# A change to a kernel

A Trainium2 kernel in raw Bass. Each change is traced through the code before it is run; then its result is given, and at the end why.

## The inputs

From the reference program:

~~~python
kernel_name = 'mk_decoder_postln_d1_seqx_r8_706f54'
~~~

The reference program's inputs, by name, type and shape:

~~~text
x: float32 [4, 512, 128]
ctx_1024: float32 [4, 77, 128]
L0_attn_W_in: float32 [642, 128]
L0_attn_conv_w: float32 [384, 1, 4]
L0_attn_conv_b: float32 [384]
L0_attn_A_log: float32 [2]
L0_attn_dt_bias: float32 [2]
L0_attn_D_skip: float32 [2]
L0_attn_W_out: float32 [128, 256]
L0_xattn_Wq: float32 [128, 128]
L0_xattn_bq: float32 [128]
L0_xattn_Wk: float32 [128, 128]
L0_xattn_bk: float32 [128]
L0_xattn_Wv: float32 [128, 128]
L0_xattn_bv: float32 [128]
L0_xattn_Wo: float32 [128, 128]
L0_xattn_bo: float32 [128]
L0_ffn_router_w: float32 [8, 128]
L0_ffn_w1: float32 [8, 256, 128]
L0_ffn_v1: float32 [8, 256, 128]
L0_ffn_w2: float32 [8, 256, 128]
~~~

## The kernel

This version passes the check below. Parts that the changes do not touch are left out, as marked.

~~~python
from contextlib import ExitStack
import numpy as np
import concourse.bass as bass
from concourse import mybir
F32 = mybir.dt.float32
F32R = mybir.dt.float32r
U32 = mybir.dt.uint32
ALU = mybir.AluOpType
ACT = mybir.ActivationFunctionType
AX = mybir.AxisListType
P = 128
NB, L, D = 4, 512, 128
NT = L // P
NS = 64
NC = 3
TAPS = 4
NH = 2
HA, DH, G, J = 16, 8, 4, 4
S = 77
E, FC = 8, 2
U = E * FC
EPS = 1e-5
UNDERFLOW = -110.0
LOG_TERMS = 8
SCALE = float(DH) ** -0.5
CW, CB, ALOG, DTB, DSK, BQ, BK, BV = 0, 12, 15, 17, 19, 21, 25, 29
NSMALL = 30
IDENT, TRI, LAST, ONES, MQ, MK, KEEP, IND, SELC, IOTA = 0, 128, 256, 384, 512, 513, 514, 515, 531, 539
NCST = 547
WZ, WX, WDT = 0, 256, 640
# ... lines 31 to 48 left out
def decoder_kernel(nc, x_feat, x_tok, ctx_feat, small, cst, bo_row, w_in, w_out, wq, wk, wv, wo,
                   router, w1, v1, w2, out):
    with ExitStack() as ctx:
        def sb(name, shape, dt=F32):
            return ctx.enter_context(nc.sbuf_tensor(name, shape, dt))
        def sem(name):
            return ctx.enter_context(nc.semaphore(name))
        xfH = sb("xfH", [P, NB * L], F32R)
        xfL = sb("xfL", [P, NB * L], F32R)
        sm = sb("sm", [P, NSMALL])
        con = sb("con", [P, NCST])
        bo = sb("bo", [P, D])
        winH = sb("winH", [P, 640], F32R)
        winL = sb("winL", [P, 640], F32R)
# ... lines 63 to 71 left out
        ident = con[:, IDENT:IDENT + P]
# ... lines 73 to 76 left out
        sel = sb("sel", [P, HA + E], F32R)
# ... lines 78 to 84 left out
        kst = sb("kst", [P, HA, S], F32R)
# ... lines 86 to 88 left out
        raw = sb("raw", [P, NC, TAPS - 1 + L])
        acc = sb("acc", [P, NC, L])
        xs = sb("xs", [P, NC, L])
        gz = sb("gz", [P, NH, L])
# ... lines 93 to 95 left out
        res = [sb(f"res{k}", [P, NT, D]) for k in range(3)]
        bst = sb("bst", [P, 3, NT, 6])
        mv = sb("mv", [P, 3, NT, 2])
        rstd = sb("rstd", [P, 3, 2, NT])
# ... lines 100 to 102 left out
        qst = sb("qst", [P, G, L], F32R)
# ... lines 104 to 106 left out
        mt = sb("mt", [P, L], F32R)
        pr = sb("pr", [P, 2, J, L])
        rsum = sb("rsum", [P, L])
        att = sb("att", [P, L])
        x2 = sb("x2", [P, NB, NT, D])
        x2H = sb("x2H", [P, L], F32R)
        x2L = sb("x2L", [P, L], F32R)
        lg = sb("lg", [P, 6, NT, E])
# ... lines 115 to 117 left out
        topf = sb("topf", [P, NT, 8])
        stage = sb("stage", [P, 8, L])
        mt_u, mt_h, ye = stage[:, 0:2, :], stage[:, 2:5, :], stage[:, 5:7, :]
        xf = x2[:, :, :, :].rearrange("p b t d -> p (b t d)")
        win = gz[:, :, :].rearrange("p h l -> p (h l)")[:, 0:642]
        wqk = dd
        wkH, wkL, cxH, cxL = qst[:, 0, :], qst[:, 1, :], qst[:, 2, 0:NB * S], qst[:, 3, 0:NB * S]
# ... lines 125 to 137 left out
        F = [ctx.enter_context(nc.psum_tensor(f"front{i}", [P, 512], F32)) for i in range(4)]
        M = [ctx.enter_context(nc.psum_tensor(f"moe{i}", [P, 512], F32)) for i in range(3)]
        Y = ctx.enter_context(nc.psum_tensor("moe_y", [P, 512], F32))
        ld_x, ld_tok, ld_late, ld_ctx, ld_w, ld_c, ld_moe = (sem(n) for n in (
            "ld_x", "ld_tok", "ld_late", "ld_ctx", "ld_w", "ld_c", "ld_moe"))
        c_low, stored = sem("c_low"), sem("stored")
# ... lines 144 to 146 left out
            "keyS", "key_in", "val_p", "val_in", "zero", "sel", "moeH", "moeL", "half")}
        counts = dict(
            proj=5, csb=2, xtT=2, btT=1, gdot=1, upd=2, ydot=2, wout_d=1, x1T=1, qdot=4, tsc=16,
            mT=1, ksc=8, pv=4, wo_d=1, x2T=1, logit=1, ab=2 * U, w2d=U,
            raw_c=3, tap0=3, tanh_c=3, tanh_z=2, ecs_r=2, dec=2, xtok_r=2, x1h=1, q32_r=4, mt_r=1,
            prob=8, attb_r=1, x2h=1, x2c_r=1, lexp=1, tanh_m=U, ye_r=E,
            conv=9, xs_r=3, gz_r=2, dd_r=8, bw_r=6, gm_r=1, m_r=8, s_r=6, y1_r=2,
            res0=1, res1=1, stat0=4, stat1=4, stat2=4, mv0=4, mv1=4, mv2=4,
            norm0=4, norm1=4, norm2=4, x1l=1, qh_r=4, qst_r=4, tmax=16, msplit=3,
# ... lines 156 to 159 left out
        done = {n: sem(n) for n in counts}
        def reach(eng, name, b, k, alone=False):
            if k <= 0:
                return
            v = counts[name] * b + k
            if not isinstance(v, int):
                if alone:
                    v = eng.to_reg(v)
                    eng.wait_ge(ld_c, 32)
                eng.wait_ge(done[name], v)
            elif v > 0:
                eng.wait_ge(done[name], v)
        def row(b):
            return bass.ds(b * L, L)
        block = ctx.enter_context(nc.Block())
        LAST_TAP = (2, 0, 1)
        AT_CONV, AT_SCAN, AT_GATE, AT_NORM1, AT_QUERY, AT_MAX, AT_SCORE, AT_SUM, AT_NORM2 = (
            range(0, 4), range(4, 6), range(6, 7), range(7, 9), range(9, 10), range(10, 12),
            range(12, 13), range(13, 15), range(15, 16))
        @block.sync
        def _(sp):
            sp.dma_start(win, w_in).then_inc(ld_w, 16)
            sp.dma_start(con[:, :], cst).then_inc(ld_c, 16)
            sp.dma_start(sm[:, :], small).then_inc(ld_c, 16)
            sp.dma_start(xf, x_feat).then_inc(ld_x, 16)
            sp.dma_start(cx, ctx_feat).then_inc(ld_ctx, 16)
            sp.dma_start(wqk[:, 1, :], wk).then_inc(ld_ctx, 16)
            sp.dma_start(wqk[:, 0, :], wq).then_inc(ld_ctx, 16)
            sp.dma_start(wvs[:, :], wv).then_inc(ld_ctx, 16)
            sp.dma_start(wout[:, :, :], w_out).then_inc(ld_late, 16)
            sp.dma_start(bo[:, :], bo_row).then_inc(ld_late, 16)
            sp.dma_start(wos[:, :], wo).then_inc(ld_late, 16)
            sp.dma_start(wr[:, :], router).then_inc(ld_late, 16)
            sp.dma_start(w1s[:, 0, :], w1).then_inc(ld_moe, 16)
            sp.dma_start(w1s[:, 1, :], v1).then_inc(ld_moe, 16)
            sp.dma_start(w2s[:, :, :], w2).then_inc(ld_moe, 16)
            def load_tokens(b):
                reach(sp, "res0", b - 1, 1)
                sp.dma_start(xt[:, :, :], x_tok[:, b, :, :]).then_inc(ld_tok, 16)
            def lower_c(b):
                reach(sp, "csd_r", b - 1, 2)
                reach(sp, "gdot", b - 1, 1)
                reach(sp, "xs_r", b, 1)
                sp.dma_start(clow[:, :], xs[NS:P, 2, :]).then_inc(c_low, 16)
            def store(b):
                reach(sp, "norm2", b, 4)
                sp.dma_start(out[:, b, :, :], x2[:, b, :, :]).then_inc(stored, 16)
            load_tokens(0)
            lower_c(0)
            with sp.Fori(1, NB) as b:
                load_tokens(b)
                lower_c(b)
                store(b - 1)
            store(NB - 1)
            sp.wait_ge(stored, 16 * NB)
        @block.tensor
        def _(pe):
            def split3(o, wH, wL, xH, xL, signal):
                pe.matmul(o, wH, xH, start=True, stop=False)
                pe.matmul(o, wH, xL, start=False, stop=False)
                pe.matmul(o, wL, xH, start=False, stop=True).then_inc(signal, 1)
            def setup():
                pe.wait_ge(ld_x, 16)
                pe.wait_ge(ld_w, 16)
                for t in range(NB * NT):
                    mm = pe.matmul(F[0][:, NH * t:NH * t + NH], xf[:, t * P:(t + 1) * P],
                                   win[:, WDT:WDT + NH], start=True, stop=True)
                mm.then_inc(su["dt_p"], 1)
                pe.wait_ge(ld_c, 32)
                pe.wait_ge(su["dta"], 2)
                pe.matmul(F[1][:, 0:NB * NT * NH], tri, dta[:, :], start=True, stop=True).then_inc(su["cs_p"], 1)
                pe.wait_ge(su["cs"], 1)
                pe.matmul(F[2][:, 0:NB * NT * NH].rearrange("p (b c) -> p b c", b=NB), last,
                          sc[:, :, 0, :], start=True, stop=True).then_inc(su["end_p"], 1)
                pe.wait_ge(su["high"], 6)
                pe.wait_ge(su["low"], 6)
                pe.wait_ge(su["end_d"], 1)
                pe.wait_ge(su["total"], 1)
                for g in range(G):
                    split3(F[g][:, 0:NB * S], wkH[:, g * P:(g + 1) * P], wkL[:, g * P:(g + 1) * P],
                           cxH, cxL, su["key_p"])
                for b in range(NB):
                    mm = pe.matmul(M[0][0:S, b * D:(b + 1) * D], cx[:, b * S:(b + 1) * S], wvs[:, :],
                                   start=True, stop=True)
                mm.then_inc(su["val_p"], 1)
            def unit(m, u):
                e, f = divmod(u, FC)
                for which in range(2):
                    k = 2 * u + which
                    if k >= 3:
                        reach(pe, "moe_u" if (k - 3) % 2 == 0 else "moe_h", m, (k - 3) // 2 + 1)
                    w = slice(u * P, (u + 1) * P)
                    split3(M[k % 3][:, :], w1H[:, which, w], w1L[:, which, w], x2H[:, :], x2L[:, :], done["ab"])
                if u >= 2:
                    down(m, u - 2)
# ... lines 255 to 264 left out
            def logits(b):
                reach(pe, "x2c_r", b, 1)
                for t in range(NT):
                    mm = pe.matmul(Y[:, t * E:(t + 1) * E], x2c[:, t * P:(t + 1) * P], wr[:, :],
                                   start=True, stop=True)
                mm.then_inc(done["logit"], 1)
                reach(pe, "x2h", b, 1)
                reach(pe, "x2l", b, 1)
            def experts_end(m):
                down(m, U - 2)
                down(m, U - 1)
            def units(m, which):
                if m is not None:
                    for u in which:
                        unit(m, u)
            def front(b, m):
                if m is not None:
                    logits(m)
                for i, col in enumerate((WX, WX + P, WX + 2 * P, WZ, WZ + P)):
                    if i == 4:
                        reach(pe, "tap0", b, 1)
                    split3(F[i % 4][:, :], winH[:, col:col + P], winL[:, col:col + P],
                           xfH[:, row(b)], xfL[:, row(b)], done["proj"])
                reach(pe, "scb_r", b, 1)
                for h in range(NH):
                    reach(pe, "tap0", b, 2 + h)
                    for c in range(NT):
                        col = scb[:, 0, NH * c + h:NH * c + h + 1]
                        mm = pe.matmul(F[1 + h][:, c * P:(c + 1) * P], col.to_broadcast([P, P]), ident,
# ... lines 294 to 296 left out
                for h in range(NH):
                    reach(pe, "xs_r", b, h + 2)
                    reach(pe, "gz_r", b, h + 1)
                    for c in range(NT):
                        mm = pe.transpose(F[(3, 0)[h]][:, c * P:(c + 1) * P], xs[:, h, c * P:(c + 1) * P], ident)
                    mm.then_inc(done["xtT"], 1)
                reach(pe, "dd_r", b, 4, alone=True)
                reach(pe, "ecs_r", b, 1, alone=True)
# ... lines 305 to 352 left out
                reach(pe, "copies", b, 4)
                for i in range(NT * G):
                    t, g = divmod(i, G)
                    if i == NT * G // 2:
                        units(m, AT_MAX[0:1])
                    if t == 0:
                        reach(pe, "qst_r", b, g + 1)
                    else:
                        reach(pe, "tmax", b, i - 3)
                    pe.matmul(F[g][:, 0:J * S], qst[:, g, t * P:(t + 1) * P],
                              kst[:, J * g:J * g + J, :].rearrange("p j s -> p (j s)"),
                              start=True, stop=True).then_inc(done["tsc"], 1)
                units(m, AT_MAX[1:])
                reach(pe, "msplit", b, 3)
                for t in range(NT):
                    mm = pe.transpose(F[0][0:2 * HA, t * P:(t + 1) * P],
                                      smHL[:, t, :, :].rearrange("p k h -> p (k h)"), ident)
                mm.then_inc(done["mT"], 1)
                reach(pe, "mt_r", b, 1)
                def scores(p):
                    reach(pe, "prob", b, p)
                    for i in range(2):
                        h = 2 * p + i
                        pe.matmul(F[i][0:S, :], kst[:, h, :], qst[:, h // J, :], start=True, stop=False)
                        mm = pe.matmul(F[i][0:S, :], sel[:, h:h + 1].to_broadcast([P, S]), mt[:, :], start=False, stop=True)
                    mm.then_inc(done["ksc"], 1)
                def values(g):
                    reach(pe, "prob", b, 2 * g + 2)
                    if g == 0:
                        reach(pe, "copies", b, 8)
                    for o, w in ((F[2], lambda h: vst[:, h, :]), (F[3], lambda h: ones[:, 32 * g:32 * g + 32])):
                        for j in range(J):
                            mm = pe.matmul(o[32 * j:32 * j + 32, :], w(J * g + j), pr[:, g % 2, j, :],
                                           start=(g == 0), stop=(g == G - 1))
                    mm.then_inc(done["pv"], 1)
                scores(0)
                for p in range(1, 8):
                    if p == 4:
                        units(m, AT_SCORE)
                    scores(p)
                    if p % 2 == 0:
                        values(p // 2 - 1)
                values(G - 1)
                units(m, AT_SUM)
                reach(pe, "attb_r", b, 1)
                for t in range(NT):
                    mm = pe.matmul(F[0][:, t * D:(t + 1) * D], att[:, t * P:(t + 1) * P], wos[:, :],
                                   start=True, stop=True)
                mm.then_inc(done["wo_d"], 1)
                units(m, AT_NORM2)
                if m is not None:
                    experts_end(m)
                reach(pe, "norm1", b, 4)
                for t in range(NT):
                    mm = pe.transpose(F[1][:, t * P:(t + 1) * P], res[1][:, t, :], ident)
                mm.then_inc(done["x2T"], 1)
            setup()
            pe.wait_ge(su["key32"], G)
            pe.wait_ge(ld_late, 64)
            pe.wait_ge(su["zero"], 5)
            pe.wait_ge(su["sel"], 1)
            front(0, None)
            pe.wait_ge(su["val_in"], 1)
            pe.wait_ge(su["moeH"], 2)
            pe.wait_ge(su["moeL"], 2)
            pe.wait_ge(ld_moe, 48)
            with pe.Fori(1, NB) as b:
                front(b, b - 1)
            logits(NB - 1)
            for u in range(U):
                unit(NB - 1, u)
            experts_end(NB - 1)
        @block.scalar
        def _(act):
# ... lines 427 to 456 left out
            def expert_out(m, e):
                reach(act, "w2d", m, FC * e + FC)
                reach(act, "yadd", m, e - 1)
                if e == 0:
                    reach(act, "lgv", m, 10)
                for t in range(NT):
                    i = act.mul(ye[:, e % 2, t * D:(t + 1) * D], Y[:, t * D:(t + 1) * D], lg[:, 5, t, e:e + 1])
                i.then_inc(done["ye_r"], 1)
            def unit(m, u):
                if u >= 4 and u % 2 == 0:
                    expert_out(m, u // 2 - 2)
                reach(act, "ab", m, 2 * u + 1)
                reach(act, "moe_h", m, u - 1)
                act.activation(mt_u[:, u % 2, :], M[2 * u % 3][:, :], ACT.Tanh).then_inc(done["tanh_m"], 1)
            def units(m, which):
                if m is not None:
                    for u in which:
                        unit(m, u)
            def experts_end(m):
                expert_out(m, E - 2)
                expert_out(m, E - 1)
            def router(m):
                reach(act, "lgv", m, 2)
                act.activation(lg[:, 1, :, :], lg[:, 0, :, :], ACT.Exp).then_inc(done["lexp"], 1)
            def front(b, m):
                for i in range(NC):
                    reach(act, "proj", b, i + 1)
                    reach(act, "conv", b - 1, 9)
                    act.activation(raw[:, i, TAPS - 1:], F[i][:, :], ACT.Copy).then_inc(done["raw_c"], 1)
                    reach(act, "xs_r", b - 1, 3)
                    act.activation(acc[:, i, :], F[i][:, :], ACT.Identity,
                                   bias=cwh[:, NC * TAPS + i:NC * TAPS + i + 1],
                                   scale=cwh[:, TAPS * i + 3:TAPS * i + 4]).then_inc(done["tap0"], 1)
                for h in range(NH):
                    reach(act, "proj", b, 4 + h)
                    reach(act, "gz_r", b - 1, 2)
                    act.activation(gz[:, h, :], F[(3, 0)[h]][:, :], ACT.Tanh).then_inc(done["tanh_z"], 1)
                for h in range(NH):
                    reach(act, "csb", b, h + 1)
                    reach(act, "csd_r", b - 1, 2)
                    act.activation(ecs[:, h, :], F[1 + h][0:NS, :], ACT.Exp).then_inc(done["ecs_r"], 1)
                units(m, AT_CONV[0:1])
                if m is not None:
                    router(m)
                for k, i in enumerate(LAST_TAP):
                    reach(act, "conv", b, 7 + k)
                    act.activation(xs[:, i, :], acc[:, i, :], ACT.Tanh).then_inc(done["tanh_c"], 1)
                units(m, AT_CONV[1:2])
                for h in range(NH):
                    reach(act, "dd_r", b, 4 * h + 4)
                    act.activation(dd[:, h, :], dd[:, h, :], ACT.Exp).then_inc(done["dec"], 1)
                units(m, AT_CONV[2:])
                for h in range(NH):
                    reach(act, "xtT", b, h + 1)
                    act.copy(raw[:, h, TAPS - 1:], F[(3, 0)[h]][:, :]).then_inc(done["xtok_r"], 1)
                units(m, AT_SCAN)
                units(m, AT_GATE)
                units(m, AT_NORM1)
                reach(act, "x1T", b, 1)
                act.activation(x1H[:, :], F[3][:, :], ACT.Copy).then_inc(done["x1h"], 1)
                for g in range(G):
                    reach(act, "qdot", b, g + 1)
# ... lines 519 to 522 left out
                units(m, AT_MAX)
                reach(act, "mT", b, 1)
                act.activation(mt[0:2 * HA, :], F[0][0:2 * HA, :], ACT.Copy).then_inc(done["mt_r"], 1)
                for p in range(8):
                    if p == 4:
                        units(m, AT_SCORE)
                    reach(act, "ksc", b, p + 1)
                    g, j = divmod(2 * p, J)
                    if g >= 2:
                        reach(act, "pv", b, g - 1)
                    for i in range(2):
                        a = act.activation(pr[0:S, g % 2, j + i, :], F[i][0:S, :], ACT.Exp, scale=SCALE)
                    a.then_inc(done["prob"], 1)
                units(m, AT_SUM)
                reach(act, "att_r", b, 1)
                act.activation(att[:, :], att[:, :], ACT.Identity, bias=sm[:, BV:BV + 1]).then_inc(done["attb_r"], 1)
                units(m, AT_NORM2)
                if m is not None:
                    experts_end(m)
                reach(act, "x2T", b, 1)
                act.copy(x2c[:, :], F[1][:, :]).then_inc(done["x2c_r"], 1)
                act.activation(x2H[:, :], F[1][:, :], ACT.Copy).then_inc(done["x2h"], 1)
            setup()
            setup_experts()
            front(0, None)
            with act.Fori(1, NB) as b:
                front(b, b - 1)
            router(NB - 1)
            for u in range(U):
                unit(NB - 1, u)
            experts_end(NB - 1)
        @block.vector
        def _(dve):
            def f32(ap):
                return ap.bitcast(F32)
# ... lines 558 to 630 left out
            def unit(m, u):
                a, k = M[2 * u % 3], M[(2 * u + 1) % 3]
                reach(dve, "tanh_m", m, u + 1)
                dve.scalar_tensor_tensor(mt_u[:, u % 2, :], mt_u[:, u % 2, :], 1.0, a[:, :],
                                         ALU.add, ALU.mult).then_inc(done["moe_u"], 1)
                reach(dve, "moe_u", m, u + 1)
                reach(dve, "ab", m, 2 * u + 2)
                reach(dve, "w2d", m, u - 2)
                dve.tensor_tensor(mt_h[:, u % 3, :], mt_u[:, u % 2, :], k[:, :], ALU.mult).then_inc(done["moe_h"], 1)
            def units(m, which):
                if m is not None:
                    for u in which:
                        unit(m, u)
            def statistics(k, b):
                if k == 2:
                    reach(dve, "yadd", b, E)
                else:
                    reach(dve, f"res{k}", b, 1)
                for t in range(NT):
                    dve.bn_stats(bst[:, k, t, :], res[k][:, t, :]).then_inc(done[f"stat{k}"], 1)
                for t in range(NT):
                    reach(dve, f"stat{k}", b, t + 1, alone=True)
                    dve.bn_aggr(mv[:, k, t, :], bst[:, k, t, :]).then_inc(done[f"mv{k}"], 1)
            def normalise(k, b, out):
                reach(dve, f"mv{k}", b, NT)
                reach(dve, f"rstd{k}", b, 1)
                for t in range(NT):
                    dve.tensor_scalar(out[:, t, :], res[k][:, t, :], mv[:, k, t, 0:1], rstd[:, k, 1, t:t + 1],
                                      ALU.subtract, ALU.mult).then_inc(done[f"norm{k}"], 1)
            def experts_end(m):
                statistics(2, m)
                normalise(2, m, x2[:, m, :, :])
            def front(b, m):
                if m is not None:
                    router_logits(m)
                for s, k in enumerate((2, 1, 0)):
                    if s == 2:
                        units(m, AT_CONV[0:1])
                    for i in range(NC) if s < 2 else LAST_TAP:
                        if s == 0:
                            reach(dve, "tap0", b, i + 1)
                        else:
                            reach(dve, "conv", b, NC * (s - 1) + i + 1)
                        dve.scalar_tensor_tensor(acc[:, i, :], raw[:, i, k:k + L], cwh[:, TAPS * i + k:TAPS * i + k + 1],
                                                 acc[:, i, :], ALU.mult, ALU.add).then_inc(done["conv"], 1)
                for h in range(NH):
                    reach(dve, "tanh_z", b, h + 1)
                    dve.scalar_tensor_tensor(gz[:, h, :], gz[:, h, :], 1.0, F[(3, 0)[h]][:, :],
                                             ALU.add, ALU.mult).then_inc(done["gz_r"], 1)
                units(m, AT_CONV[1:2])
                reach(dve, "scb_r", b, 1)
                for h in range(NH):
                    reach(dve, "csb", b, h + 1)
                    reach(dve, "ecs_r", b, h + 1)
                    for c in range(NT):
                        dve.tensor_scalar(dd[:, h, c * P:(c + 1) * P], F[1 + h][:, c * P:(c + 1) * P],
                                          scb[:, 0, NH * c + h:NH * c + h + 1], 0.0,
                                          ALU.subtract, ALU.min).then_inc(done["dd_r"], 1)
                if not isinstance(b, int):
                    dve.wait_ge(c_low, 16 * b)
                for k, i in enumerate(LAST_TAP):
                    reach(dve, "tanh_c", b, k + 1)
                    dve.scalar_tensor_tensor(xs[:, i, :], xs[:, i, :], 1.0, acc[:, i, :],
                                             ALU.add, ALU.mult).then_inc(done["xs_r"], 1)
                units(m, AT_CONV[2:3])
                if m is not None:
                    router(m)
                units(m, AT_CONV[3:])
                reach(dve, "btT", b, 1)
                for h in range(NH):
                    for c in range(NT - 1):
                        dve.tensor_scalar(bw[:, h, c, :], F[1][:, c * NS:(c + 1) * NS],
                                          scb[:, 2, NH * c + h:NH * c + h + 1], None, ALU.mult).then_inc(done["bw_r"], 1)
                reach(dve, "gdot", b, 1)
                dve.tensor_tensor(gm[:, :].rearrange("p (c q) -> p c q", c=NT),
# ... lines 706 to 747 left out
                units(m, AT_QUERY)
                for i in range(NT * G):
                    t, g = divmod(i, G)
                    if i == 3 * NT * G // 4:
                        units(m, AT_MAX[0:1])
                    reach(dve, "tsc", b, i + 1)
                    dve.tensor_reduce(smax[:, t, J * g:J * g + J], F[g][:, 0:J * S].rearrange("p (j s) -> p j s", j=J),
                                      AX.X, ALU.max).then_inc(done["tmax"], 1)
                reach(dve, "tmax", b, NT * G)
                dve.tensor_copy(smH[:, :, :], smax[:, :, :]).then_inc(done["msplit"], 1)
                reach(dve, "msplit", b, 1)
                dve.tensor_copy(smHL[:, :, 0, :], f32(smH[:, :, :])).then_inc(done["msplit"], 1)
                dve.tensor_tensor(smHL[:, :, 1, :], smax[:, :, :], f32(smH[:, :, :]), ALU.subtract).then_inc(done["msplit"], 1)
                units(m, AT_MAX[1:])
                units(m, AT_SCORE)
                reach(dve, "pv", b, G)
                dve.reciprocal(rsum[:, :], F[3][:, :]).then_inc(done["rs_r"], 1)
                units(m, AT_SUM)
                reach(dve, "rs_r", b, 1)
                dve.tensor_tensor(att[:, :], F[2][:, :], rsum[:, :], ALU.mult).then_inc(done["att_r"], 1)
                reach(dve, "wo_d", b, 1)
                reach(dve, "bo_r", b, 1)
                if m is not None:
                    reach(dve, "yadd", m, 1)
                dve.tensor_tensor(res[1][:, :, :], F[0][:, :].rearrange("p (t d) -> p t d", t=NT),
                                  x1bo[:, :, :], ALU.add).then_inc(done["res1"], 1)
                statistics(1, b)
                units(m, AT_NORM2)
                normalise(1, b, res[1])
                reach(dve, "x2h", b, 1)
                dve.tensor_tensor(x2L[:, :], F[1][:, :], f32(x2H[:, :]), ALU.subtract).then_inc(done["x2l"], 1)
                if m is not None:
                    experts_end(m)
            def per_expert(ap):
                return ap.unsqueeze(2).broadcast_to([P, NT, E])
            def router_logits(b):
                logits = Y[:, 0:NT * E].rearrange("p (t e) -> p t e", t=NT)
                reach(dve, "logit", b, 1)
                dve.tensor_reduce(lmx[:, 0, :], logits, AX.X, ALU.max).then_inc(done["lgv"], 1)
                reach(dve, "lgv", b, 1)
                dve.tensor_tensor(lg[:, 0, :, :], logits, per_expert(lmx[:, 0, :]), ALU.subtract).then_inc(done["lgv"], 1)
# ... lines 789 to 818 left out
            front(0, None)
            with dve.Fori(1, NB) as b:
                front(b, b - 1)
            router_logits(NB - 1)
            router(NB - 1)
            for u in range(U):
                unit(NB - 1, u)
            experts_end(NB - 1)
        @block.gpsimd
        def _(pool):
            def setup():
                pool.memset(half[:, :], -0.5).then_inc(su["half"], 1)
                pool.memset(raw[:, :, 0:TAPS - 1], 0.0).then_inc(su["zero"], 1)
                pool.memset(kst[:, :, :].bitcast(F32), 0.0).then_inc(su["zero"], 1)
                pool.memset(vst[:, :, :], 0.0).then_inc(su["zero"], 1)
                pool.memset(mt[:, :].bitcast(F32), 0.0).then_inc(su["zero"], 1)
                pool.wait_ge(su["zero"], 4)
                pool.memset(pr[64:P, :, :, :], 0.0).then_inc(su["zero"], 1)
                pool.wait_ge(su["zero"], 5)
                pool.wait_ge(ld_c, 32)
                pool.tensor_copy(sel[:, :], con[:, IND:IND + HA + E]).then_inc(su["sel"], 1)
            def setup_experts():
# ... lines 841 to 844 left out
                pool.wait_ge(su["moeH"], 2)
                pool.tensor_tensor(w1L[:, 1, :], w1s[:, 1, :], w1H[:, 1, :].bitcast(F32), ALU.subtract).then_inc(su["moeL"], 1)
            def expert_add(m, e):
                reach(pool, "yadd", m, e)
                reach(pool, "ye_r", m, e + 1)
                pool.tensor_tensor(res[2][:, :, :], ye[:, e % 2, :].rearrange("p (t d) -> p t d", t=NT),
                                   res[1 if e == 0 else 2][:, :, :], ALU.add).then_inc(done["yadd"], 1)
            def unit(m, u):
                if u >= 4 and u % 2 == 0:
                    expert_add(m, u // 2 - 2)
            def experts_end(m):
                expert_add(m, E - 2)
                expert_add(m, E - 1)
                deviation(2, m)
            def units(m, which):
                if m is not None:
                    for u in which:
                        unit(m, u)
            def deviation(k, b):
                reach(pool, f"mv{k}", b, NT, alone=True)
                pool.tensor_scalar(rstd[:, k, 0, :], mv[:, k, :, 1], EPS, None, ALU.add).then_inc(done[f"eps{k}"], 1)
                reach(pool, f"eps{k}", b, 1)
                pool.tensor_tensor(rstd[:, k, 1, :], rstd[:, k, 0, :], half[:, :], ALU.pow).then_inc(done[f"rstd{k}"], 1)
            def front(b, m):
                reach(pool, "wo_d", b - 1, 1)
                pool.tensor_copy(scb[:, :, :], sc[:, b, :, :]).then_inc(done["scb_r"], 1)
                if isinstance(b, int):
                    pool.wait_ge(su["key_in"], G)
# ... lines 873 to 898 left out
                units(m, AT_QUERY)
                units(m, AT_MAX)
                units(m, AT_SCORE)
                units(m, AT_SUM)
                deviation(1, b)
                units(m, AT_NORM2)
                if m is not None:
                    experts_end(m)
            setup()
            pool.wait_ge(su["end_w"], 1)
            pool.wait_ge(su["total"], 1)
            pool.wait_ge(ld_late, 64)
            setup_experts()
            front(0, None)
            with pool.Fori(1, NB) as b:
                front(b, b - 1)
            for u in range(U):
                unit(NB - 1, u)
            experts_end(NB - 1)
def kernel(**inputs):
# ... lines 919 to 955 left out
    args = {k: nc.dram_tensor(k, v.shape, mybir.dt.from_np(v.dtype), kind="ExternalInput").ap()
            for k, v in arrays.items()}
    out = nc.dram_tensor("out", (P, NB, NT, D), F32, kind="ExternalOutput").ap()
# ... lines 959 to 962 left out
~~~

## The check

Each version is built for the chip and then run in the instruction-level simulator with its race detector on. The run must end, and the outputs must be finite and agree with the reference within bounds. A version can fail by a data race, a semaphore race, a deadlock, NaN or inf, wrong values, a read of memory that it has not written, or a refusal by the build. The simulator fills memory that was never written with NaN and refuses most reads of bytes that still belong to an earlier tile. The race detector takes semaphore waits and drains, with what follows from them, as order. Queue order serves between TensorE's matmuls and transposes, except in the row-tile case below; on another engine it does not order a compute instruction's write after an earlier compute instruction's read, whatever the distance. It also counts as data races, when nothing orders them, two engines on one PSUM bank and 32-partition quadrant, reads included; two matmuls from different row tiles of one tiling mode into one bank and quadrant; and two Pool instructions in which different Q7 cores both read or both write the same 16 partitions, the cores being counted from each operand's start partition. A wait on an engine's compute instruction covers its earlier compute instructions. Most reads of SBUF or PSUM bytes last written under another tensor's name are refused, padding included.

## Change 1, to the kernel above

~~~diff
--- before.py
+++ after.py
@@ -53,6 +53,7 @@
             return ctx.enter_context(nc.sbuf_tensor(name, shape, dt))
         def sem(name):
             return ctx.enter_context(nc.semaphore(name))
+        xf = sb("xf", [P, NB * L])
         xfH = sb("xfH", [P, NB * L], F32R)
         xfL = sb("xfL", [P, NB * L], F32R)
         sm = sb("sm", [P, NSMALL])
@@ -108,7 +109,6 @@
         pr = sb("pr", [P, 2, J, L])
         rsum = sb("rsum", [P, L])
         att = sb("att", [P, L])
-        x2 = sb("x2", [P, NB, NT, D])
         x2H = sb("x2H", [P, L], F32R)
         x2L = sb("x2L", [P, L], F32R)
         lg = sb("lg", [P, 6, NT, E])
@@ -118,7 +118,6 @@
         topf = sb("topf", [P, NT, 8])
         stage = sb("stage", [P, 8, L])
         mt_u, mt_h, ye = stage[:, 0:2, :], stage[:, 2:5, :], stage[:, 5:7, :]
-        xf = x2[:, :, :, :].rearrange("p b t d -> p (b t d)")
         win = gz[:, :, :].rearrange("p h l -> p (h l)")[:, 0:642]
         wqk = dd
         wkH, wkL, cxH, cxL = qst[:, 0, :], qst[:, 1, :], qst[:, 2, 0:NB * S], qst[:, 3, 0:NB * S]
@@ -147,9 +146,9 @@
             "keyS", "key_in", "val_p", "val_in", "zero", "sel", "moeH", "moeL", "half")}
         counts = dict(
             proj=5, csb=2, xtT=2, btT=1, gdot=1, upd=2, ydot=2, wout_d=1, x1T=1, qdot=4, tsc=16,
-            mT=1, ksc=8, pv=4, wo_d=1, x2T=1, logit=1, ab=2 * U, w2d=U,
+            mT=1, ksc=HA, pv=4, wo_d=1, x2T=1, logit=1, ab=2 * U, w2d=U,
             raw_c=3, tap0=3, tanh_c=3, tanh_z=2, ecs_r=2, dec=2, xtok_r=2, x1h=1, q32_r=4, mt_r=1,
-            prob=8, attb_r=1, x2h=1, x2c_r=1, lexp=1, tanh_m=U, ye_r=E,
+            prob=HA, attb_r=1, x2h=1, x2c_r=1, lexp=1, tanh_m=U, ye_r=E,
             conv=9, xs_r=3, gz_r=2, dd_r=8, bw_r=6, gm_r=1, m_r=8, s_r=6, y1_r=2,
             res0=1, res1=1, stat0=4, stat1=4, stat2=4, mv0=4, mv1=4, mv2=4,
             norm0=4, norm1=4, norm2=4, x1l=1, qh_r=4, qst_r=4, tmax=16, msplit=3,
@@ -173,15 +172,16 @@
             return bass.ds(b * L, L)
         block = ctx.enter_context(nc.Block())
         LAST_TAP = (2, 0, 1)
-        AT_CONV, AT_SCAN, AT_GATE, AT_NORM1, AT_QUERY, AT_MAX, AT_SCORE, AT_SUM, AT_NORM2 = (
-            range(0, 4), range(4, 6), range(6, 7), range(7, 9), range(9, 10), range(10, 12),
-            range(12, 13), range(13, 15), range(15, 16))
+        AT_CONV, AT_SCAN, AT_GATE, AT_NORM1, AT_QUERY, AT_MAX, AT_SCORE = (
+            range(0, 3), range(3, 5), range(5, 6), range(6, 8), range(8, 9), range(9, 11), range(11, 16))
+        def at_score(g):
+            return AT_SCORE[g:g + 1] if g < G - 1 else AT_SCORE[g:]
         @block.sync
         def _(sp):
             sp.dma_start(win, w_in).then_inc(ld_w, 16)
             sp.dma_start(con[:, :], cst).then_inc(ld_c, 16)
             sp.dma_start(sm[:, :], small).then_inc(ld_c, 16)
-            sp.dma_start(xf, x_feat).then_inc(ld_x, 16)
+            sp.dma_start(xf[:, :], x_feat).then_inc(ld_x, 16)
             sp.dma_start(cx, ctx_feat).then_inc(ld_ctx, 16)
             sp.dma_start(wqk[:, 1, :], wk).then_inc(ld_ctx, 16)
             sp.dma_start(wqk[:, 0, :], wq).then_inc(ld_ctx, 16)
@@ -203,13 +203,16 @@
                 sp.dma_start(clow[:, :], xs[NS:P, 2, :]).then_inc(c_low, 16)
             def store(b):
                 reach(sp, "norm2", b, 4)
-                sp.dma_start(out[:, b, :, :], x2[:, b, :, :]).then_inc(stored, 16)
+                sp.dma_start(out[:, b, :, :], res[2][:, :, :]).then_inc(stored, 16)
             load_tokens(0)
             lower_c(0)
             with sp.Fori(1, NB) as b:
                 load_tokens(b)
                 lower_c(b)
                 store(b - 1)
+                total = sp.to_reg(16 * b)
+                sp.wait_ge(ld_c, 32)
+                sp.wait_ge(stored, total)
             store(NB - 1)
             sp.wait_ge(stored, 16 * NB)
         @block.tensor
@@ -277,17 +280,23 @@
                 if m is not None:
                     for u in which:
                         unit(m, u)
+            def router(m):
+                reach(pe, "norm1", m, 4)
+                for t in range(NT):
+                    mm = pe.transpose(F[0][:, t * P:(t + 1) * P], res[1][:, t, :], ident)
+                mm.then_inc(done["x2T"], 1)
+                logits(m)
             def front(b, m):
-                if m is not None:
-                    logits(m)
                 for i, col in enumerate((WX, WX + P, WX + 2 * P, WZ, WZ + P)):
+                    if i == 3 and m is not None:
+                        router(m)
                     if i == 4:
-                        reach(pe, "tap0", b, 1)
-                    split3(F[i % 4][:, :], winH[:, col:col + P], winL[:, col:col + P],
+                        reach(pe, "tap0", b, 3)
+                    split3(F[(1, 2, 3, 0, 3)[i]][:, :], winH[:, col:col + P], winL[:, col:col + P],
                            xfH[:, row(b)], xfL[:, row(b)], done["proj"])
                 reach(pe, "scb_r", b, 1)
                 for h in range(NH):
-                    reach(pe, "tap0", b, 2 + h)
+                    reach(pe, "tap0", b, 1 + h)
                     for c in range(NT):
                         col = scb[:, 0, NH * c + h:NH * c + h + 1]
                         mm = pe.matmul(F[1 + h][:, c * P:(c + 1) * P], col.to_broadcast([P, P]), ident,
@@ -298,7 +307,7 @@
                     reach(pe, "xs_r", b, h + 2)
                     reach(pe, "gz_r", b, h + 1)
                     for c in range(NT):
-                        mm = pe.transpose(F[(3, 0)[h]][:, c * P:(c + 1) * P], xs[:, h, c * P:(c + 1) * P], ident)
+                        mm = pe.transpose(F[(0, 3)[h]][:, c * P:(c + 1) * P], xs[:, h, c * P:(c + 1) * P], ident)
                     mm.then_inc(done["xtT"], 1)
                 reach(pe, "dd_r", b, 4, alone=True)
                 reach(pe, "ecs_r", b, 1, alone=True)
@@ -353,8 +362,8 @@
                 reach(pe, "copies", b, 4)
                 for i in range(NT * G):
                     t, g = divmod(i, G)
-                    if i == NT * G // 2:
-                        units(m, AT_MAX[0:1])
+                    if i in (8, 12):
+                        units(m, AT_MAX[i // 4 - 2:i // 4 - 1])
                     if t == 0:
                         reach(pe, "qst_r", b, g + 1)
                     else:
@@ -362,22 +371,20 @@
                     pe.matmul(F[g][:, 0:J * S], qst[:, g, t * P:(t + 1) * P],
                               kst[:, J * g:J * g + J, :].rearrange("p j s -> p (j s)"),
                               start=True, stop=True).then_inc(done["tsc"], 1)
-                units(m, AT_MAX[1:])
                 reach(pe, "msplit", b, 3)
                 for t in range(NT):
                     mm = pe.transpose(F[0][0:2 * HA, t * P:(t + 1) * P],
                                       smHL[:, t, :, :].rearrange("p k h -> p (k h)"), ident)
                 mm.then_inc(done["mT"], 1)
                 reach(pe, "mt_r", b, 1)
-                def scores(p):
-                    reach(pe, "prob", b, p)
-                    for i in range(2):
-                        h = 2 * p + i
-                        pe.matmul(F[i][0:S, :], kst[:, h, :], qst[:, h // J, :], start=True, stop=False)
-                        mm = pe.matmul(F[i][0:S, :], sel[:, h:h + 1].to_broadcast([P, S]), mt[:, :], start=False, stop=True)
-                    mm.then_inc(done["ksc"], 1)
+                def scores(h):
+                    i = h % 2
+                    reach(pe, "prob", b, h - 1)
+                    pe.matmul(F[i][0:S, :], kst[:, h, :], qst[:, h // J, :], start=True, stop=False)
+                    pe.matmul(F[i][0:S, :], sel[:, h:h + 1].to_broadcast([P, S]), mt[:, :],
+                              start=False, stop=True).then_inc(done["ksc"], 1)
                 def values(g):
-                    reach(pe, "prob", b, 2 * g + 2)
+                    reach(pe, "prob", b, J * g + J)
                     if g == 0:
                         reach(pe, "copies", b, 8)
                     for o, w in ((F[2], lambda h: vst[:, h, :]), (F[3], lambda h: ones[:, 32 * g:32 * g + 32])):
@@ -385,27 +392,21 @@
                             mm = pe.matmul(o[32 * j:32 * j + 32, :], w(J * g + j), pr[:, g % 2, j, :],
                                            start=(g == 0), stop=(g == G - 1))
                     mm.then_inc(done["pv"], 1)
-                scores(0)
-                for p in range(1, 8):
-                    if p == 4:
-                        units(m, AT_SCORE)
-                    scores(p)
-                    if p % 2 == 0:
-                        values(p // 2 - 1)
+                for h in range(HA):
+                    scores(h)
+                    g, j = divmod(h, J)
+                    if j == 1:
+                        units(m, at_score(g))
+                        if g:
+                            values(g - 1)
                 values(G - 1)
-                units(m, AT_SUM)
+                if m is not None:
+                    experts_end(m)
                 reach(pe, "attb_r", b, 1)
                 for t in range(NT):
                     mm = pe.matmul(F[0][:, t * D:(t + 1) * D], att[:, t * P:(t + 1) * P], wos[:, :],
                                    start=True, stop=True)
                 mm.then_inc(done["wo_d"], 1)
-                units(m, AT_NORM2)
-                if m is not None:
-                    experts_end(m)
-                reach(pe, "norm1", b, 4)
-                for t in range(NT):
-                    mm = pe.transpose(F[1][:, t * P:(t + 1) * P], res[1][:, t, :], ident)
-                mm.then_inc(done["x2T"], 1)
             setup()
             pe.wait_ge(su["key32"], G)
             pe.wait_ge(ld_late, 64)
@@ -418,7 +419,7 @@
             pe.wait_ge(ld_moe, 48)
             with pe.Fori(1, NB) as b:
                 front(b, b - 1)
-            logits(NB - 1)
+            router(NB - 1)
             for u in range(U):
                 unit(NB - 1, u)
             experts_end(NB - 1)
@@ -475,6 +476,10 @@
             def experts_end(m):
                 expert_out(m, E - 2)
                 expert_out(m, E - 1)
+            def columns(m):
+                reach(act, "x2T", m, 1)
+                act.activation(x2H[:, :], F[0][:, :], ACT.Copy).then_inc(done["x2h"], 1)
+                act.copy(x2c[:, :], F[0][:, :]).then_inc(done["x2c_r"], 1)
             def router(m):
                 reach(act, "lgv", m, 2)
                 act.activation(lg[:, 1, :, :], lg[:, 0, :, :], ACT.Exp).then_inc(done["lexp"], 1)
@@ -482,15 +487,17 @@
                 for i in range(NC):
                     reach(act, "proj", b, i + 1)
                     reach(act, "conv", b - 1, 9)
-                    act.activation(raw[:, i, TAPS - 1:], F[i][:, :], ACT.Copy).then_inc(done["raw_c"], 1)
+                    act.activation(raw[:, i, TAPS - 1:], F[1 + i][:, :], ACT.Copy).then_inc(done["raw_c"], 1)
                     reach(act, "xs_r", b - 1, 3)
-                    act.activation(acc[:, i, :], F[i][:, :], ACT.Identity,
+                    act.activation(acc[:, i, :], F[1 + i][:, :], ACT.Identity,
                                    bias=cwh[:, NC * TAPS + i:NC * TAPS + i + 1],
                                    scale=cwh[:, TAPS * i + 3:TAPS * i + 4]).then_inc(done["tap0"], 1)
+                if m is not None:
+                    columns(m)
                 for h in range(NH):
                     reach(act, "proj", b, 4 + h)
                     reach(act, "gz_r", b - 1, 2)
-                    act.activation(gz[:, h, :], F[(3, 0)[h]][:, :], ACT.Tanh).then_inc(done["tanh_z"], 1)
+                    act.activation(gz[:, h, :], F[(0, 3)[h]][:, :], ACT.Tanh).then_inc(done["tanh_z"], 1)
                 for h in range(NH):
                     reach(act, "csb", b, h + 1)
                     reach(act, "csd_r", b - 1, 2)
@@ -501,14 +508,13 @@
                 for k, i in enumerate(LAST_TAP):
                     reach(act, "conv", b, 7 + k)
                     act.activation(xs[:, i, :], acc[:, i, :], ACT.Tanh).then_inc(done["tanh_c"], 1)
-                units(m, AT_CONV[1:2])
+                units(m, AT_CONV[1:])
                 for h in range(NH):
                     reach(act, "dd_r", b, 4 * h + 4)
                     act.activation(dd[:, h, :], dd[:, h, :], ACT.Exp).then_inc(done["dec"], 1)
-                units(m, AT_CONV[2:])
                 for h in range(NH):
                     reach(act, "xtT", b, h + 1)
-                    act.copy(raw[:, h, TAPS - 1:], F[(3, 0)[h]][:, :]).then_inc(done["xtok_r"], 1)
+                    act.copy(raw[:, h, TAPS - 1:], F[(0, 3)[h]][:, :]).then_inc(done["xtok_r"], 1)
                 units(m, AT_SCAN)
                 units(m, AT_GATE)
                 units(m, AT_NORM1)
@@ -523,30 +529,24 @@
                 units(m, AT_MAX)
                 reach(act, "mT", b, 1)
                 act.activation(mt[0:2 * HA, :], F[0][0:2 * HA, :], ACT.Copy).then_inc(done["mt_r"], 1)
-                for p in range(8):
-                    if p == 4:
-                        units(m, AT_SCORE)
-                    reach(act, "ksc", b, p + 1)
-                    g, j = divmod(2 * p, J)
-                    if g >= 2:
+                for h in range(HA):
+                    g, j = divmod(h, J)
+                    reach(act, "ksc", b, h + 1)
+                    if g >= 2 and j == 0:
                         reach(act, "pv", b, g - 1)
-                    for i in range(2):
-                        a = act.activation(pr[0:S, g % 2, j + i, :], F[i][0:S, :], ACT.Exp, scale=SCALE)
-                    a.then_inc(done["prob"], 1)
-                units(m, AT_SUM)
+                    act.activation(pr[0:S, g % 2, j, :], F[h % 2][0:S, :], ACT.Exp, scale=SCALE).then_inc(done["prob"], 1)
+                    if j == 1:
+                        units(m, at_score(g))
+                if m is not None:
+                    experts_end(m)
                 reach(act, "att_r", b, 1)
                 act.activation(att[:, :], att[:, :], ACT.Identity, bias=sm[:, BV:BV + 1]).then_inc(done["attb_r"], 1)
-                units(m, AT_NORM2)
-                if m is not None:
-                    experts_end(m)
-                reach(act, "x2T", b, 1)
-                act.copy(x2c[:, :], F[1][:, :]).then_inc(done["x2c_r"], 1)
-                act.activation(x2H[:, :], F[1][:, :], ACT.Copy).then_inc(done["x2h"], 1)
             setup()
             setup_experts()
             front(0, None)
             with act.Fori(1, NB) as b:
                 front(b, b - 1)
+            columns(NB - 1)
             router(NB - 1)
             for u in range(U):
                 unit(NB - 1, u)
@@ -657,15 +657,15 @@
                 for t in range(NT):
                     dve.tensor_scalar(out[:, t, :], res[k][:, t, :], mv[:, k, t, 0:1], rstd[:, k, 1, t:t + 1],
                                       ALU.subtract, ALU.mult).then_inc(done[f"norm{k}"], 1)
-            def experts_end(m):
-                statistics(2, m)
-                normalise(2, m, x2[:, m, :, :])
             def front(b, m):
                 if m is not None:
-                    router_logits(m)
+                    add_attention(m)
                 for s, k in enumerate((2, 1, 0)):
-                    if s == 2:
-                        units(m, AT_CONV[0:1])
+                    if s == 1 and m is not None:
+                        normalise(1, m, res[1])
+                    if s == 2 and m is not None:
+                        low_columns(m)
+                        router_logits(m)
                     for i in range(NC) if s < 2 else LAST_TAP:
                         if s == 0:
                             reach(dve, "tap0", b, i + 1)
@@ -675,9 +675,9 @@
                                                  acc[:, i, :], ALU.mult, ALU.add).then_inc(done["conv"], 1)
                 for h in range(NH):
                     reach(dve, "tanh_z", b, h + 1)
-                    dve.scalar_tensor_tensor(gz[:, h, :], gz[:, h, :], 1.0, F[(3, 0)[h]][:, :],
+                    dve.scalar_tensor_tensor(gz[:, h, :], gz[:, h, :], 1.0, F[(0, 3)[h]][:, :],
                                              ALU.add, ALU.mult).then_inc(done["gz_r"], 1)
-                units(m, AT_CONV[1:2])
+                units(m, AT_CONV[0:1])
                 reach(dve, "scb_r", b, 1)
                 for h in range(NH):
                     reach(dve, "csb", b, h + 1)
@@ -688,14 +688,14 @@
                                           ALU.subtract, ALU.min).then_inc(done["dd_r"], 1)
                 if not isinstance(b, int):
                     dve.wait_ge(c_low, 16 * b)
+                units(m, AT_CONV[1:2])
                 for k, i in enumerate(LAST_TAP):
                     reach(dve, "tanh_c", b, k + 1)
                     dve.scalar_tensor_tensor(xs[:, i, :], xs[:, i, :], 1.0, acc[:, i, :],
                                              ALU.add, ALU.mult).then_inc(done["xs_r"], 1)
-                units(m, AT_CONV[2:3])
                 if m is not None:
                     router(m)
-                units(m, AT_CONV[3:])
+                units(m, AT_CONV[2:])
                 reach(dve, "btT", b, 1)
                 for h in range(NH):
                     for c in range(NT - 1):
@@ -748,7 +748,7 @@
                 units(m, AT_QUERY)
                 for i in range(NT * G):
                     t, g = divmod(i, G)
-                    if i == 3 * NT * G // 4:
+                    if i == 12:
                         units(m, AT_MAX[0:1])
                     reach(dve, "tsc", b, i + 1)
                     dve.tensor_reduce(smax[:, t, J * g:J * g + J], F[g][:, 0:J * S].rearrange("p (j s) -> p j s", j=J),
@@ -762,22 +762,20 @@
                 units(m, AT_SCORE)
                 reach(dve, "pv", b, G)
                 dve.reciprocal(rsum[:, :], F[3][:, :]).then_inc(done["rs_r"], 1)
-                units(m, AT_SUM)
                 reach(dve, "rs_r", b, 1)
                 dve.tensor_tensor(att[:, :], F[2][:, :], rsum[:, :], ALU.mult).then_inc(done["att_r"], 1)
+                if m is not None:
+                    statistics(2, m)
+            def add_attention(b):
                 reach(dve, "wo_d", b, 1)
                 reach(dve, "bo_r", b, 1)
-                if m is not None:
-                    reach(dve, "yadd", m, 1)
                 dve.tensor_tensor(res[1][:, :, :], F[0][:, :].rearrange("p (t d) -> p t d", t=NT),
                                   x1bo[:, :, :], ALU.add).then_inc(done["res1"], 1)
                 statistics(1, b)
-                units(m, AT_NORM2)
-                normalise(1, b, res[1])
+            def low_columns(b):
                 reach(dve, "x2h", b, 1)
-                dve.tensor_tensor(x2L[:, :], F[1][:, :], f32(x2H[:, :]), ALU.subtract).then_inc(done["x2l"], 1)
-                if m is not None:
-                    experts_end(m)
+                reach(dve, "x2c_r", b, 1)
+                dve.tensor_tensor(x2L[:, :], F[0][:, :], f32(x2H[:, :]), ALU.subtract).then_inc(done["x2l"], 1)
             def per_expert(ap):
                 return ap.unsqueeze(2).broadcast_to([P, NT, E])
             def router_logits(b):
@@ -819,11 +817,14 @@
             front(0, None)
             with dve.Fori(1, NB) as b:
                 front(b, b - 1)
+            add_attention(NB - 1)
+            normalise(1, NB - 1, res[1])
+            low_columns(NB - 1)
             router_logits(NB - 1)
             router(NB - 1)
             for u in range(U):
                 unit(NB - 1, u)
-            experts_end(NB - 1)
+            statistics(2, NB - 1)
         @block.gpsimd
         def _(pool):
             def setup():
@@ -847,6 +848,10 @@
             def expert_add(m, e):
                 reach(pool, "yadd", m, e)
                 reach(pool, "ye_r", m, e + 1)
+                if e == 0 and isinstance(m, int):
+                    pool.wait_ge(stored, 16 * m)
+                elif e == 0:
+                    pool.wait_ge(ld_tok, 16 * (m + 2))
                 pool.tensor_tensor(res[2][:, :, :], ye[:, e % 2, :].rearrange("p (t d) -> p t d", t=NT),
                                    res[1 if e == 0 else 2][:, :, :], ALU.add).then_inc(done["yadd"], 1)
             def unit(m, u):
@@ -856,6 +861,10 @@
                 expert_add(m, E - 2)
                 expert_add(m, E - 1)
                 deviation(2, m)
+                reach(pool, "rstd2", m, 1, alone=True)
+                for t in range(NT):
+                    pool.tensor_scalar(res[2][:, t, :], res[2][:, t, :], mv[:, 2, t, 0:1], rstd[:, 2, 1, t:t + 1],
+                                       ALU.subtract, ALU.mult).then_inc(done["norm2"], 1)
             def units(m, which):
                 if m is not None:
                     for u in which:
@@ -866,6 +875,8 @@
                 reach(pool, f"eps{k}", b, 1)
                 pool.tensor_tensor(rstd[:, k, 1, :], rstd[:, k, 0, :], half[:, :], ALU.pow).then_inc(done[f"rstd{k}"], 1)
             def front(b, m):
+                if m is not None:
+                    deviation(1, m)
                 reach(pool, "wo_d", b - 1, 1)
                 pool.tensor_copy(scb[:, :, :], sc[:, b, :, :]).then_inc(done["scb_r"], 1)
                 if isinstance(b, int):
@@ -899,9 +910,6 @@
                 units(m, AT_QUERY)
                 units(m, AT_MAX)
                 units(m, AT_SCORE)
-                units(m, AT_SUM)
-                deviation(1, b)
-                units(m, AT_NORM2)
                 if m is not None:
                     experts_end(m)
             setup()
@@ -912,6 +920,7 @@
             front(0, None)
             with pool.Fori(1, NB) as b:
                 front(b, b - 1)
+            deviation(1, NB - 1)
             for u in range(U):
                 unit(NB - 1, u)
             experts_end(NB - 1)
~~~

### Trace

1. Hunks in order.
   - `xf` gets its own [P, 2048] F32 buffer, and `x2`, of the same size, goes.
   - `ksc` and `prob` count 16 per block instead of 8.
   - The stages hold units 0-2, 3-4, 5, 6-7, 8, 9-10 and 11-15.
   - SP stores from `res[2]` and then waits on `stored`.
   - PE projects into F[1], F[2], F[3], F[0], F[3]. The x2 transpose moves to F[0] inside the next block.
   - xtT moves to F[0] and F[3]. Scores run per head.
   - ACT gets `columns`. DVE gets `add_attention` and `low_columns`. Pool gets the waits on `stored`/`ld_tok`, the final normalisation and `deviation(1, m)` at the start of `front`.

2. `xf` is written by `sp.dma_start(xf[:, :], x_feat)`, and PE waits `ld_x` 16 before slicing it. The size is 4*512*4 = 8192 bytes per partition, equal to what `x2` gave back. The printed uses slice it legally. Uses in the omitted setup are not shown.

3. Projection banks. At the end of block b-1, F[2] and F[3] hold the value sums. DVE reads F[3] (`rs_r`) and then F[2] (`att_r`), ACT waits `att_r`, and PE waits `attb_r` before `wo_d`. F[1] was last read by the Exp of head 15, and `values(3)` waits `prob` 16. So F[1..3] are free. For block 0, `key32`, `end_d` and `total` come first.
   - i=4 reuses F[3] after `tap0` 3, which is ACT's last read of F[3].
   - csb writes F[1] after `tap0` 1 and F[2] after `tap0` 2. These match `F[1 + i]`.

4. F[0]. Does the transpose of m overwrite the attention output while DVE reads it? `router` waits `norm1` 4, issued by DVE after the `res1` read. Then `columns` reads F[0] twice, and `low_columns` waits both `x2h` and `x2c_r` before its own read, so ACT and DVE never share the bank. `logits` ends with `reach(pe, "x2l", b, 1)` before i=3 writes F[0]. Next, xtT head 0 writes F[0] after `gz_r` 1 and head 1 writes F[3] after `gz_r` 2, matching `F[(0, 3)[h]]` in DVE. The omitted PE lines that later use these banks cannot be traced.

5. Can the head of block b=1 (m=0) lock?
   - DVE: `wo_d` 1, `res1`, statistics, taps s=0.
   - Pool: `deviation(1, 0)` needs `mv1` 4, given by those statistics, and yields `rstd1`.
   - DVE then normalises, and PE, after three projections, transposes.
   - ACT finishes three taps (no wait on the new block's DVE work) and runs `columns`.
   - DVE runs s=1, then x2L, then waits `logit`, which PE issues after `x2c_r` and before it waits `x2l`.
   
   Every edge goes forward. The tail makes the same sequence with m=3.

6. Early units. DVE unit 0 follows gz and needs ACT unit 0, which follows both ecs. Those need csb, hence `scb_r`, and Pool gives it after `deviation(1, m)`. ACT units 1 and 2 now precede the dec Exp. Unit 2 needs `ab` 5 and `moe_h` 1; PE's k=4 needs `moe_h` 1 and k=3 needs `moe_u` 1, both from DVE unit 0. PE's k=5 needs `moe_u` 2, from DVE unit 1, now after dd_r. That waits `tanh_m` 2, and ACT unit 1 precedes dec. No printed edge returns to dec. PE's placement of these units is left out.

7. AT_MAX. PE places unit 9 at i=8 and unit 10 at i=12. For k=21 PE needs `moe_u` 10, from DVE unit 9, which DVE runs at its own i=12 before waiting `tsc` 13. It needs only `tsc` 12, already issued. ACT runs both units before `mT`. DVE unit 10 follows msplit, so PE's `msplit` 3 does not depend on it.

8. Scores. `scores(h)` waits `prob` h-1: h=2 waits 1 (head 0, F[0]), h=15 waits 14 (head 13, F[1]). `values(g)` waits 4g+4. ACT at h=8 waits `pv` 1, issued by PE at h=5 after unit 12, and ACT runs unit 12 at h=5, before h=8. ACT at h=12 waits `pv` 2, issued at PE h=9 after unit 13, whose ACT part follows head 9. At h=13 PE runs 14 and 15; k=31 needs `moe_u` 15, from ACT unit 14 after head 13, and ACT has passed `pv` 2. `experts_end` on PE precedes the `attb_r` wait and on ACT precedes `att_r`; DVE needs only units 11-15 and `pv` 4 for att. No cycle.

9. `res[2]` reuse. Can `expert_add(m, 0)` overwrite data still being stored? In the loop Pool waits `ld_tok` 16*(m+2). For b=2, m=1 that is 48, so load 2 has landed. SP issued it after `wait_ge(stored, 16)`, so store 0 is complete. For b=3, m=2: 64, load 3, after `stored` 32. For b=1 it is 32 and there is no earlier store. In the tail m=3 waits `stored` 48, stores 0-2. Loads are serial, since each waits `res0` of the block before, so no two increments mix. SP's iteration b waits for b stores, fed by `norm2` of b-1, with no dependence on load b+1.

10. Pool's new `tensor_scalar`. Its operands are all F32 SBUF, two [P,1] pointers of one dtype, legal for GpSimd without PSUM. `mv2` is waited in `deviation` and `rstd2` just before. All operands start at partition 0, so each core keeps its partitions. Could the next DVE `bn_aggr` overwrite `mv[:, 2]` too early? It follows `yadd` m+1, which follows Pool's `ld_tok`/`stored` wait, hence store m, hence `norm2` m. The same chain covers Pool's next write of `rstd[:, 2]`. `bst[:, 2]` is covered by Pool's `mv2` wait through `yadd`.

11. `res[1]`. `add_attention` lost its direct `yadd` wait. Its previous value was read by Pool's `yadd` 1, and DVE waited all eight in `statistics(2, m)` at the previous block's end. PE's transposes are covered through `x2T`, `x2h`. Pool's read follows `ye_r`, ACT's `w2d`, and PE's `norm1` wait. `ye` slots across blocks close through `lgv` 10, given after DVE's `yadd` 8.

12. x2H and x2L overwrite data read by PE's last units; `x2T` m comes from PE after them. Y is written by logits after `x2c_r` m, which ACT issues after expert 7 of m-1. ACT's early raw and acc writes in block b follow `att_r` of b-1 and `proj`, covering the printed DVE and PE readers. `att` is rewritten after `wo_d`.

13. No printed line gives a fault. The riskiest new access is Pool's reuse of `res[2]` under an outstanding store, closed by SP's `stored` wait in front of the next `load_tokens` and by `pool.wait_ge(ld_tok, 16 * (m + 2))`. What remains is the omitted scan code meeting the swapped F[0]/F[3] transposes and the earlier units. The forecast is a pass.

Verdict before the run: it passes the check (chance of passing: 80 in 100).

### Result

The version passed the check.

## Why change 1 passed

A near version deadlocked:

~~~text
DeadlockException: Deadlock detected!
simulate(): machine quiescent with 14 timeline(s) still parked — deadlock:
  Core 0: DVE waits for PE, PE waits for DVE.
  The program has branches, so an instruction said to be still to come may never run.
  Core 0: DVE is stuck at I-2508 (TensorReduce, kernel.py:754): tsc (Sem149) is 24 and must be >= 25. PE I-727 (Matmult, kernel.py:371) adds 1 on each pass of its loop, and PE is stuck in that loop at I-778; 15 more instructions would add to it.
[cut]
~~~

From that version to this one:

~~~diff
--- before.py
+++ after.py
@@ -363,6 +363,6 @@
                 for i in range(NT * G):
                     t, g = divmod(i, G)
-                    if i == NT * G // 2:
-                        units(m, AT_MAX)
+                    if i in (8, 12):
+                        units(m, AT_MAX[i // 4 - 2:i // 4 - 1])
                     if t == 0:
                         reach(pe, "qst_r", b, g + 1)
@@ -749,6 +749,6 @@
                 for i in range(NT * G):
                     t, g = divmod(i, G)
-                    if i == NT * G // 2 + G:
-                        units(m, AT_MAX)
+                    if i == 12:
+                        units(m, AT_MAX[0:1])
                     reach(dve, "tsc", b, i + 1)
                     dve.tensor_reduce(smax[:, t, J * g:J * g + J], F[g][:, 0:J * S].rearrange("p (j s) -> p j s", j=J),
@@ -759,4 +759,5 @@
                 dve.tensor_copy(smHL[:, :, 0, :], f32(smH[:, :, :])).then_inc(done["msplit"], 1)
                 dve.tensor_tensor(smHL[:, :, 1, :], smax[:, :, :], f32(smH[:, :, :]), ALU.subtract).then_inc(done["msplit"], 1)
+                units(m, AT_MAX[1:])
                 units(m, AT_SCORE)
                 reach(dve, "pv", b, G)
~~~

The place that could most easily break is the exchange of units 9 and 10 inside the score-maximum loop. PE's `unit` waits before k=21 (unit 10) for `moe_u` (21-3)//2+1 = 10, which DVE's unit 9 gives. DVE runs unit 9 at `i == 12`, after `tsc` 12 of the block.

In the near version PE ran both units at `i == NT * G // 2`, that is 8, with only eight `tsc` increments issued. With b=1 that is 16+8 = 24. DVE sat at its i=8, waiting for 16+9 = 25, four trips before its unit 9. This matches "tsc (Sem149) is 24 and must be >= 25". The message does not name PE's wait; it is likely `moe_u` 10.

Here `if i in (8, 12)` gives PE unit 9 at 8 and unit 10 at 12. Unit 9 needs `moe_h` 8 and `moe_u` 9, both from DVE units up to 8, placed before the loop. At 12 PE has issued `tsc` 12, so DVE reaches unit 9. DVE's unit 10 now follows `msplit`, so PE's `msplit` 3 does not depend on it. The deciding rule is in the code: an engine must issue what its partner consumes before it waits on the partner's later result. The lines of `down` are left out.

On a chip. No chip run of this version is shown, and a pass in the simulator leaves that open.

The trace in hindsight. Step 7 decided it: it took k=21 and `moe_u` 10 and showed that DVE's unit 9 "needs only `tsc` 12, already issued". That is the edge on which the near version hung. Step 8 is false in "k=31 needs `moe_u` 15, from ACT unit 14": DVE's unit 14 increments `moe_u` to 15, after ACT's tanh. The conclusion holds, since ACT runs units 14 and 15 straight after head 13.

Steps 2, 4, 6, 11 and 13 touch left-out lines: setup, the later uses of F[0] and F[3], PE's placement of early units, and the giver of `lgv` 10. The pass settles those doubts for the simulator only. Step 13 ranked the `res[2]` reuse as riskiest; its closure recounts correctly, with 48 for m=1 and 64 for m=2.

To carry over. When units of a second pipeline are moved inside a loop in which two engines feed each other, compute for each unit the waits of its matmuls and check that the partner reaches the producing unit with only the increments already issued at that trip.
